# Tail of a ViT tower kernel: output store by chunks, MoE pair sums and routing order on VectorE

A Trainium2 kernel in raw Bass, reviewed for correctness before it was run.

## The reference

~~~python
import numpy as np
import jax
import jax.numpy as jnp
def _softmax(x, axis=-1):
    return jax.nn.softmax(x, axis=axis)
def _gelu(x):
    return jax.nn.gelu(x, approximate=True)
def _silu(x):
    return jax.nn.silu(x)
def _sigmoid(x):
    return jax.nn.sigmoid(x)
def _layernorm(x, axis=-1, eps=1e-05):
    m = jnp.mean(x, axis=axis, keepdims=True)
    v = jnp.var(x, axis=axis, keepdims=True)
    return (x - m) / jnp.sqrt(v + eps)
def _scatter_add(tgt, idx, src, axis=0):
    return tgt.at[idx].add(src)
def _segment_sum(src, seg, n):
    return jax.ops.segment_sum(src, seg, n)
kernel_name = 'mk_vit_tower_d1_tok_img256_r4_5933b8'
def setup_inputs(seed: int=0):
    np.random.seed(seed)
    _w = jnp.asarray
    def _rec_inputs():
        import jax
        import jax.numpy as jnp
        _rk = jax.random.key(seed)
        x = -0.0003702 + 0.999946 * jax.random.normal(jax.random.fold_in(_rk, 1), (64, 1, 96, 96), jnp.float32)
        return x
    x = _rec_inputs()
    def _L0_tok_setup():
        import jax, jax.numpy as jnp
        import numpy as np
        PH, PW = (64, 25)
        SH, SW = (64, 12)
        def _unfold(x, ph, pw, sh, sw):
            B, C, H, W = x.shape
            nh = (H - ph) // sh + 1
            nw = (W - pw) // sw + 1
            rows = jnp.arange(nh)[:, None] * sh + jnp.arange(ph)[None, :]
            cols = jnp.arange(nw)[:, None] * sw + jnp.arange(pw)[None, :]
            p = x[:, :, rows, :]
            p = p[:, :, :, :, cols]
            p = jnp.transpose(p, (0, 2, 4, 1, 3, 5))
            return p.reshape(B, nh * nw, C * ph * pw)
        key = jax.random.key(seed)
        kx, kw = jax.random.split(key, 2)
        x = jax.random.normal(kx, (64, 1, 64, 1000), dtype=jnp.float32)
        in_dim = 1 * PH * PW
        weight = jax.random.normal(kw, (in_dim, 64), dtype=jnp.float32) / np.sqrt(in_dim).astype(np.float32)
        bias = jnp.zeros((64,), dtype=jnp.float32)
        return {'x': x, 'weight': weight, 'bias': bias}
    _L0_tok_all = _L0_tok_setup()
    _L0_tok_in = {k: v for k, v in _L0_tok_all.items() if k in ('weight', 'bias')}
    del _L0_tok_all
    def _L0_attn_setup():
        import jax, jax.numpy as jnp
        import numpy as np
        SEQ_LEN = 512
        EMBED_DIM = 64
        BATCH = 8
        LN_EPS = 1e-05
        def _layernorm(x, g, b):
            mu = jnp.mean(x, axis=-1, keepdims=True)
            var = jnp.mean(jnp.square(x - mu), axis=-1, keepdims=True)
            return (x - mu) * jax.lax.rsqrt(var + LN_EPS) * g + b
        key = jax.random.key(seed)
        ks = jax.random.split(key, 8)
        C = EMBED_DIM
        x = jax.random.normal(ks[0], (BATCH, SEQ_LEN, C), dtype=jnp.float32)
        qkv_w = jax.random.normal(ks[1], (C, 3 * C), dtype=jnp.float32) * 0.02
        qkv_b = jnp.zeros((3 * C,), dtype=jnp.float32)
        proj_w = jax.random.normal(ks[2], (C, C), dtype=jnp.float32) * 0.02
        proj_b = jnp.zeros((C,), dtype=jnp.float32)
        ln1_g = jnp.ones((C,), dtype=jnp.float32)
        ln1_b = jnp.zeros((C,), dtype=jnp.float32)
        ln2_g = jnp.ones((C,), dtype=jnp.float32)
        ln2_b = jnp.zeros((C,), dtype=jnp.float32)
        bias_table = jax.random.truncated_normal(ks[3], -2.0, 2.0, (2 * SEQ_LEN - 1,), dtype=jnp.float32) * 0.02
        scale = jnp.asarray(1.0 / np.sqrt(C), dtype=jnp.float32)
        return {'x': x, 'ln1_g': ln1_g, 'ln1_b': ln1_b, 'qkv_w': qkv_w, 'qkv_b': qkv_b, 'bias_table': bias_table, 'scale': scale, 'proj_w': proj_w, 'proj_b': proj_b, 'ln2_g': ln2_g, 'ln2_b': ln2_b}
    _L0_attn_all = _L0_attn_setup()
    _L0_attn_in = {k: v for k, v in _L0_attn_all.items() if k in ('ln1_g', 'ln1_b', 'qkv_w', 'qkv_b', 'bias_table', 'scale', 'proj_w', 'proj_b', 'ln2_g', 'ln2_b')}
    del _L0_attn_all
    def _L0_ffn_setup():
        import jax, jax.numpy as jnp
        import numpy as np
        D_MODEL = 64
        N_EXPERTS = 16
        HIDDEN = 128
        SCALE = 0.02
        key = jax.random.key(seed)
        ks = jax.random.split(key, 5)
        x = jax.random.normal(ks[0], (4, 2048, D_MODEL), dtype=jnp.float32)
        gate_w = jax.random.normal(ks[1], (D_MODEL, N_EXPERTS), dtype=jnp.float32) * SCALE
        gate_b = jnp.zeros((N_EXPERTS,), dtype=jnp.float32)
        w1 = jax.random.normal(ks[2], (N_EXPERTS, D_MODEL, HIDDEN), dtype=jnp.float32) * SCALE
        w2 = jax.random.normal(ks[3], (N_EXPERTS, D_MODEL, HIDDEN), dtype=jnp.float32) * SCALE
        w3 = jax.random.normal(ks[4], (N_EXPERTS, HIDDEN, D_MODEL), dtype=jnp.float32) * SCALE
        return {'x': x, 'gate_w': gate_w, 'gate_b': gate_b, 'w1': w1, 'w2': w2, 'w3': w3}
    _L0_ffn_all = _L0_ffn_setup()
    _L0_ffn_in = {k: v for k, v in _L0_ffn_all.items() if k in ('gate_w', 'gate_b', 'w1', 'w2', 'w3')}
    del _L0_ffn_all
    return {'x': x, 'L0_tok_weight': _L0_tok_in['weight'], 'L0_tok_bias': _L0_tok_in['bias'], 'L0_attn_ln1_g': _L0_attn_in['ln1_g'], 'L0_attn_ln1_b': _L0_attn_in['ln1_b'], 'L0_attn_qkv_w': _L0_attn_in['qkv_w'], 'L0_attn_qkv_b': _L0_attn_in['qkv_b'], 'L0_attn_bias_table': _L0_attn_in['bias_table'], 'L0_attn_scale': _L0_attn_in['scale'], 'L0_attn_proj_w': _L0_attn_in['proj_w'], 'L0_attn_proj_b': _L0_attn_in['proj_b'], 'L0_attn_ln2_g': _L0_attn_in['ln2_g'], 'L0_attn_ln2_b': _L0_attn_in['ln2_b'], 'L0_ffn_gate_w': _L0_ffn_in['gate_w'], 'L0_ffn_gate_b': _L0_ffn_in['gate_b'], 'L0_ffn_w1': _L0_ffn_in['w1'], 'L0_ffn_w2': _L0_ffn_in['w2'], 'L0_ffn_w3': _L0_ffn_in['w3']}
def reference(x, L0_tok_weight, L0_tok_bias, L0_attn_ln1_g, L0_attn_ln1_b, L0_attn_qkv_w, L0_attn_qkv_b, L0_attn_bias_table, L0_attn_scale, L0_attn_proj_w, L0_attn_proj_b, L0_attn_ln2_g, L0_attn_ln2_b, L0_ffn_gate_w, L0_ffn_gate_b, L0_ffn_w1, L0_ffn_w2, L0_ffn_w3):
    import jax
    import jax.numpy as jnp
    def _L0_tok_ref(x, weight, bias):
        import jax, jax.numpy as jnp
        import numpy as np
        PH, PW = (64, 25)
        SH, SW = (64, 12)
        def _unfold(x, ph, pw, sh, sw):
            B, C, H, W = x.shape
            nh = (H - ph) // sh + 1
            nw = (W - pw) // sw + 1
            rows = jnp.arange(nh)[:, None] * sh + jnp.arange(ph)[None, :]
            cols = jnp.arange(nw)[:, None] * sw + jnp.arange(pw)[None, :]
            p = x[:, :, rows, :]
            p = p[:, :, :, :, cols]
            p = jnp.transpose(p, (0, 2, 4, 1, 3, 5))
            return p.reshape(B, nh * nw, C * ph * pw)
        p = _unfold(x, PH, PW, SH, SW)
        return jax.nn.gelu(jnp.einsum('bnk,kd->bnd', p, weight) + bias, approximate=False)
    def _L0_attn_ref(x, ln1_g, ln1_b, qkv_w, qkv_b, bias_table, scale, proj_w, proj_b, ln2_g, ln2_b):
        import jax, jax.numpy as jnp
        import numpy as np
        SEQ_LEN = 512
        EMBED_DIM = 64
        BATCH = 8
        LN_EPS = 1e-05
        def _layernorm(x, g, b):
            mu = jnp.mean(x, axis=-1, keepdims=True)
            var = jnp.mean(jnp.square(x - mu), axis=-1, keepdims=True)
            return (x - mu) * jax.lax.rsqrt(var + LN_EPS) * g + b
        B, N, C = x.shape
        h = _layernorm(x, ln1_g, ln1_b)
        qkv = h @ qkv_w + qkv_b
        q, k, v = jnp.split(qkv, 3, axis=-1)
        coords = jnp.arange(N)
        rel_idx = coords[None, :] - coords[:, None] + (N - 1)
        rel_bias = bias_table[rel_idx]
        attn = jnp.einsum('bnc,bmc->bnm', q, k) + rel_bias
        attn = jax.nn.softmax(attn, axis=-1) * scale
        out = jnp.einsum('bnm,bmc->bnc', attn, v)
        out = out @ proj_w + proj_b
        out = _layernorm(out, ln2_g, ln2_b)
        return out
    def _L0_ffn_ref(x, gate_w, gate_b, w1, w2, w3):
        import jax, jax.numpy as jnp
        import numpy as np
        D_MODEL = 64
        N_EXPERTS = 16
        HIDDEN = 128
        SCALE = 0.02
        n_experts = w1.shape[0]
        logits = jnp.einsum('bsd,de->bse', x, gate_w) + gate_b
        probs = jax.nn.softmax(logits, axis=-1)
        top_probs, top_idx = jax.lax.top_k(probs, 2)
        top_probs = top_probs / jnp.sum(top_probs, axis=-1, keepdims=True)
        dispatch = jnp.sum(jax.nn.one_hot(top_idx, n_experts, dtype=x.dtype) * top_probs[..., None], axis=-2)
        h1 = jnp.einsum('bsd,edh->bseh', x, w1)
        h2 = jnp.einsum('bsd,edh->bseh', x, w2)
        hidden = jax.nn.silu(h1) * h2
        expert_out = jnp.einsum('bseh,eho->bseo', hidden, w3)
        return jnp.einsum('bseo,bse->bso', expert_out, dispatch)
    h = _L0_tok_ref(x, L0_tok_weight, L0_tok_bias)
    h = h + _L0_attn_ref(_layernorm(h, axis=-1), L0_attn_ln1_g, L0_attn_ln1_b, L0_attn_qkv_w, L0_attn_qkv_b, L0_attn_bias_table, L0_attn_scale, L0_attn_proj_w, L0_attn_proj_b, L0_attn_ln2_g, L0_attn_ln2_b)
    h = h + _L0_ffn_ref(_layernorm(h, axis=-1), L0_ffn_gate_w, L0_ffn_gate_b, L0_ffn_w1, L0_ffn_w2, L0_ffn_w3)
    return h
_drawn_inputs = setup_inputs
def setup_inputs(seed=0):
    import zlib
    import numpy as np
    out = dict(_drawn_inputs(seed))
    spreads = {'L0_tok_bias': (0.0, 0.1),
     'L0_attn_ln1_g': (1.0, 0.6),
     'L0_attn_ln1_b': (0.0, 0.8),
     'L0_attn_qkv_b': (0.0, 0.455),
     'L0_attn_proj_b': (0.0, 0.1),
     'L0_attn_ln2_g': (1.0, 0.2),
     'L0_attn_ln2_b': (0.0, 0.1),
     'L0_ffn_gate_b': (0.0, 0.8)}
    factors = {'L0_attn_qkv_w': 4.601,
     'L0_attn_bias_table': 8.0,
     'L0_attn_proj_w': 2.842,
     'L0_ffn_gate_w': 8.0,
     'L0_ffn_w1': 8.0,
     'L0_ffn_w2': 8.0,
     'L0_ffn_w3': 8.0}
    for name, (base, spread) in spreads.items():
        noise = np.random.default_rng([zlib.crc32(name.encode()), seed]).standard_normal(out[name].shape)
        drawn = base * np.exp(spread * noise) if base else spread * noise
        out[name] = jnp.asarray(drawn.astype(out[name].dtype))
    for name, factor in factors.items():
        out[name] = (out[name] * factor).astype(out[name].dtype)
    return out
~~~

## The kernel before

This version passed the check below.

~~~python
from contextlib import ExitStack
import concourse.bass as bass
from concourse import mybir
ALU = mybir.AluOpType
ACT = mybir.ActivationFunctionType
F32 = mybir.dt.float32
F32R = mybir.dt.float32r
U32 = mybir.dt.uint32
AX_X = mybir.AxisListType.X
IMAGES, SIDE = 64, 96
PH, PW, STRIDE = 64, 25, 12
SEQ = (SIDE - PW) // STRIDE + 1
C = 64
COLS = STRIDE * (SEQ - 1) + PW
HCOLS = (COLS + 1) // 2
HSTEP = STRIDE // 2
TAPS = (PW + 1) // 2
TILE_IMAGES = 16
TOK = TILE_IMAGES * SEQ
TILES = IMAGES // TILE_IMAGES
CHUNK = 2
CHUNKS = TILES // CHUNK
CTOK = CHUNK * TOK
ALL = TILES * TOK
MASKED = -1.0e30
EXPERTS, HIDDEN, TOP = 16, 128, 2
GROUP = 4
EPS = 1e-5
FFN_COLS = 2 * GROUP * HIDDEN + GROUP * C
WARM = 11
FOLD_TAP = 8
F = (2, 3, 5, 2)
KEEP, KEEP1 = 12, 2
ROUND = (6, 8, 10, 10)
RING = 8
PRING = 4
DOWN_AFTER = (3, 5, 7, 9, 11, 13, 15, 15)
WEIGH_AFTER = (8, 9, 10, 11, 12, 13, 15, 15)
SUMMED = EXPERTS // 2 - 2
SMALL, SMALL_COLS = {}, 0
for _name, _rows, _n in (("tokb", 128, 1), ("ln1_b", C, 1), ("ln1_g", C, 1), ("scale", TOK, 1), ("qkv", C + 1, 3 * C),
                         ("proj", C + 1, C), ("ln2_g", C + 1, C), ("ln2_b", TOK, C), ("rel", TOK, SEQ),
                         ("gate_w", 128, EXPERTS), ("gate_b", 1, EXPERTS)):
    SMALL[_name] = (_rows, SMALL_COLS, _n)
    SMALL_COLS += _n
def vit_tower(nc, img_in, tokw_in, small_in, ffn_in, out):
    with ExitStack() as ctx:
        def sb(name, shape, dt=F32):
            return ctx.enter_context(nc.sbuf_tensor(name, shape, dt))
        def bank(name):
            return ctx.enter_context(nc.psum_tensor(name, [128, 512], F32))
        def sem(name):
            return ctx.enter_context(nc.semaphore(name))
        ps_a = [bank(f"ps_a{c}") for c in range(CHUNKS)]
        ps_b = [bank(f"ps_b{c}") for c in range(CHUNKS)]
        ps_c = [bank(f"ps_c{c}") for c in range(CHUNKS)]
        ps_p = bank("ps_p")
        ps_d = bank("ps_d")
        ps_y = ps_b + [ps_d, ps_p]
        ps_o = [ps_p, ps_d]
        img = sb("img", [128, IMAGES, HCOLS])
        tokw = sb("tokw", [128, TAPS, C])
        small = sb("small", [128, SMALL_COLS])
        warm = sb("warm", [128, 512], mybir.dt.bfloat16)
        ident = sb("ident", [128, 128])
        fold2 = sb("fold2", [128, C])
        half_neg = sb("half_neg", [128, TILES])
        lnL = sb("lnL", [C + 1, C + 1])
        wT = sb("wT", [C, 3, C + 1])
        G = sb("G", [C + 1, C + 1])
        projm = sb("projm", [C + 1, 1])
        projX = sb("projX", [C + 1, 2 * C])
        VW = sb("VW", [C + 1, 2 * C])
        relmask = sb("relmask", [TOK, TOK])
        ones_row = sb("ones_row", [1, TOK])
        iota16 = sb("iota16", [TOK, EXPERTS])
        gT = sb("gT", [128, CHUNKS, TOK])
        h0b = sb("h0b", [TOK, TILES, C])
        y = sb("y", [TOK, TILES, C])
        yT = sb("yT", [C + 1, ALL])
        Z = sb("Z", [C + 1, ALL])
        V = sb("V", [TOK + 1, TILES, 2 * C])
        P = sb("P", [TOK, TILES, TOK + 1])
        PT = sb("PT", [TOK + 1, TILES, TOK])
        h1 = sb("h1", [TOK, TILES, C])
        x3 = sb("x3", [TOK, TILES, 2, C])
        xs = sb("xs", [128, ALL], F32R)
        stats = sb("stats", [TOK, 3, TILES, 6])
        mv = sb("mv", [TOK, 3, TILES, 2])
        ve = sb("ve", [TOK, 3, TILES])
        rstd = sb("rstd", [TOK, 3, TILES])
        nmax = sb("nmax", [TOK, TILES])
        eps_sum2 = sb("eps_sum2", [TOK, TILES])
        top8 = sb("top8", [TOK, TILES, 8])
        idx8 = sb("idx8", [TOK, TILES, 8], U32)
        gap = sb("gap", [TOK, TILES])
        tnh = sb("tnh", [TOK, TILES])
        wtop = sb("wtop", [TOK, TILES, TOP])
        hot = sb("hot", [TOK, TILES, TOP, EXPERTS])
        disp = sb("disp", [TOK, TILES, EXPERTS])
        dT = sb("dT", [EXPERTS, ALL])
        D = sb("D", [128, EXPERTS // 2, ALL])
        ffn = sb("ffn", [128, EXPERTS // GROUP, FFN_COLS])
        whi = sb("whi", [128, 2, EXPERTS, HIDDEN], F32R)
        wlo = sb("wlo", [128, 2, EXPERTS, HIDDEN], F32R)
        sil = sb("sil", [HIDDEN, RING, ALL])
        hid = sb("hid", [HIDDEN, RING, ALL])
        prod = sb("prod", [128, PRING, ALL])
        acc = sb("acc", [128, 2, ALL])
        res = sb("res", [TOK, TILES, C])
        def part(name):
            rows, c0, n = SMALL[name]
            return small[0:rows, c0:c0 + n]
        tokb, lnb, g1col, qkvR, projR, g2row, b2row, scale_c, rel_rows, gate_w2, gate_row = (
            part(n) for n in ("tokb", "ln1_b", "ln1_g", "qkv", "proj", "ln2_g", "ln2_b", "scale", "rel",
                              "gate_w", "gate_b"))
        def raw12(e):
            return ffn[:, e // GROUP, 0:2 * GROUP * HIDDEN].rearrange(
                "p (i e h) -> p i e h", i=2, e=GROUP)[:, :, e % GROUP, :]
        def w3_of(e):
            c0 = 2 * GROUP * HIDDEN + (e % GROUP) * C
            return ffn[:, e // GROUP, c0:c0 + C]
        s_tokw, s_small, s_out = sem("s_tokw"), sem("s_small"), sem("s_out")
        s_img = [sem(f"s_img{t}") for t in range(TILES)]
        s_ffn = [sem(f"s_ffn{g}") for g in range(EXPERTS // GROUP)]
        warm_ready = sem("warm_ready")
        pool_const = sem("pool_const")
        ident_ready = sem("ident_ready")
        mask_ready = sem("mask_ready")
        half_ready = sem("half_ready")
        ones_ready = sem("ones_ready")
        fold_ready = sem("fold_ready")
        lnL_ready = sem("lnL_ready")
        projX_ready = sem("projX_ready")
        wT_psum, wT_ready = sem("wT_psum"), sem("wT_ready")
        GV_psum, GV_ready = sem("GV_psum"), sem("GV_ready")
        conv_done, gelu_done, h0_done = sem("conv_done"), sem("gelu_done"), sem("h0_done")
        ve_ready, rstd_ready = sem("ve_ready"), sem("rstd_ready")
        h0b_ready = sem("h0b_ready")
        y_ready, yT_psum, yT_ready = sem("y_ready"), sem("yT_psum"), sem("yT_ready")
        Z_psum, Z_ready, V_psum, V_ready = sem("Z_psum"), sem("Z_ready"), sem("V_psum"), sem("V_ready")
        score_done, max_ready, exp_done = sem("score_done"), sem("max_ready"), sem("exp_done")
        PT_psum, PT_ready = sem("PT_psum"), sem("PT_ready")
        attn_done, h1_ready, x3_ready = sem("attn_done"), sem("h1_ready"), sem("x3_ready")
        xT_psum, xs_round, xs_ready = sem("xT_psum"), sem("xs_round"), sem("xs_ready")
        logit_done, gap_ready, tanh_done = sem("logit_done"), sem("gap_ready"), sem("tanh_done")
        disp_ready, dT_psum, dT_ready = sem("disp_ready"), sem("dT_psum"), sem("dT_ready")
        s_D = [sem(f"s_D{p}") for p in range(EXPERTS // 2)]
        whi_ready, wlo_ready = sem("whi_ready"), sem("wlo_ready")
        up1_done, up2_done, silu_done, hid_ready = sem("up1_done"), sem("up2_done"), sem("silu_done"), sem("hid_ready")
        down_done, prod_ready, acc_done = sem("down_done"), sem("prod_ready"), sem("acc_done")
        res_psum, res_ready = sem("res_psum"), sem("res_ready")
        dve_step = sem("dve_step")
        pool_step = sem("pool_step")
        out_dst = out.rearrange("(t i) n d -> (i n) t d", t=TILES)
        block = ctx.enter_context(nc.Block())
        @block.sync
        def _(sp):
            sp.dma_start(tokw[:], tokw_in).then_inc(s_tokw, 16)
            for t in range(TILES):
                b = slice(t * TILE_IMAGES, (t + 1) * TILE_IMAGES)
                sp.dma_start(img[:, b, :], img_in[t]).then_inc(s_img[t], 16)
                if t == CHUNK - 1:
                    sp.dma_start(small[:], small_in).then_inc(s_small, 16)
            for g in range(EXPERTS // GROUP):
                sp.dma_start(ffn[:, g, :], ffn_in[g]).then_inc(s_ffn[g], 16)
            sp.wait_ge(dT_ready, 1)
            for p in range(EXPERTS // 2):
                two_rows = dT[2 * p:2 * p + 2, :].rearrange("e (a n) -> e a n", a=1).to_broadcast([2, C, ALL])
                sp.dma_start(D[:, p, :], two_rows).then_inc(s_D[p], 16)
            sp.wait_ge(res_ready, CHUNKS)
            sp.dma_start(out_dst, res[:]).then_inc(s_out, 16)
            sp.wait_ge(s_out, 16)
        @block.gpsimd
        def _(pool):
            n_step = [0]
            def link(ins):
                n_step[0] += 1
                ins.then_inc(pool_step, 1)
                pool.wait_ge(pool_step, n_step[0])
            nc.gpsimd.memset(half_neg[:], -0.5).then_inc(half_ready, 1)
            link(nc.gpsimd.memset(ident[:], 0.0))
            nc.gpsimd.affine_select(out=ident[:], in_=ident[:], compare_op=ALU.not_equal, fill=1.0, base=0,
                                    pattern=[[-1, 128]], channel_multiplier=1).then_inc(ident_ready, 1)
            nc.gpsimd.memset(ones_row[:], 1.0).then_inc(ones_ready, 1)
            pool.wait_ge(s_small, 16)
            rel_b = rel_rows.rearrange("p (a j) -> p a j", a=1).to_broadcast([TOK, TILE_IMAGES, SEQ])
            mask3 = relmask[:].rearrange("p (b j) -> p b j", j=SEQ)
            link(nc.gpsimd.affine_select(out=mask3, in_=rel_b, compare_op=ALU.is_ge, fill=MASKED, base=0,
                                         pattern=[[-SEQ, TILE_IMAGES], [0, SEQ]], channel_multiplier=1))
            nc.gpsimd.affine_select(out=mask3, in_=mask3, compare_op=ALU.is_ge, fill=MASKED, base=SEQ - 1,
                                    pattern=[[SEQ, TILE_IMAGES], [0, SEQ]], channel_multiplier=-1
                                    ).then_inc(mask_ready, 1)
            nc.gpsimd.iota(iota16[:], pattern=[[1, EXPERTS]], base=0, channel_multiplier=0,
                           allow_small_or_imprecise_dtypes=True).then_inc(pool_const, 1)
            def low_part(e):
                pool.wait_ge(whi_ready, e + 1)
                nc.gpsimd.tensor_tensor(wlo[:, :, e, :], raw12(e), whi[:, :, e, :].bitcast(F32),
                                        ALU.subtract).then_inc(wlo_ready, 1)
            def power(k, c, n):
                pool.wait_ge(ve_ready, n)
                t = slice(c * CHUNK, (c + 1) * CHUNK)
                nc.gpsimd.tensor_tensor(rstd[:, k, t], ve[:, k, t], half_neg[0:TOK, t],
                                        ALU.pow).then_inc(rstd_ready, 1)
            def add_pair(p):
                pool.wait_ge(prod_ready, p + 1)
                if p >= 2:
                    pool.wait_ge(acc_done, p - 1)
                before = prod[:, 0, :] if p == 1 else acc[:, (p - 1) % 2, :]
                nc.gpsimd.tensor_tensor(acc[:, p % 2, :], before, prod[:, p % PRING, :], ALU.add).then_inc(acc_done, 1)
            for n, (k, c) in enumerate(LN_ORDER):
                power(k, c, n + 1)
                for e in range(LOW_AFTER[n], LOW_AFTER[n + 1]):
                    low_part(e)
            for p in range(1, SUMMED):
                add_pair(p)
        @block.scalar
        def _(act):
            nc.scalar.preload_act_table(ACT.Gelu)
            act.wait_ge(s_small, 16)
            def round_weights(experts):
                for e in experts:
                    if e % GROUP == 0:
                        act.wait_ge(s_ffn[e // GROUP], 16)
                    nc.scalar.copy(whi[:, :, e, :], raw12(e)).then_inc(whi_ready, 1)
            for c in range(CHUNKS):
                act.wait_ge(conv_done, c + 1)
                nc.scalar.activation(gT[:, c, :], ps_a[c][:, 0:TOK], ACT.Gelu, bias=tokb
                                     ).then_inc(gelu_done, 1)
                if c == 0:
                    round_weights(range(0, ROUND[0]))
            nc.scalar.preload_act_table(ACT.Exp)
            round_weights(range(ROUND[0], ROUND[1]))
            for c in range(CHUNKS):
                t0 = c * CHUNK
                act.wait_ge(max_ready, c + 1)
                for t in range(CHUNK):
                    nc.scalar.activation(P[:, t0 + t, 0:TOK], ps_c[c][0:TOK, t * TOK:(t + 1) * TOK], ACT.Exp,
                                         bias=nmax[:, t0 + t:t0 + t + 1],
                                         accum_out=P[:, t0 + t, TOK:TOK + 1]).then_inc(exp_done, 1)
                act.wait_ge(V_psum, c + 1)
                nc.scalar.copy(V[0:TOK, t0:t0 + CHUNK, :], ps_b[c][0:TOK, 0:CHUNK * 2 * C].rearrange(
                    "p (t n) -> p t n", t=CHUNK)).then_inc(V_ready, 1)
                round_weights(range(ROUND[1 + c], ROUND[2 + c]))
            nc.scalar.preload_act_table(ACT.Silu)
            round_weights(range(ROUND[3], EXPERTS))
            for c in range(CHUNKS):
                act.wait_ge(xT_psum, c + 1)
                nc.scalar.copy(xs[:, c * CTOK:(c + 1) * CTOK], ps_b[c][:, 0:CTOK]).then_inc(xs_round, 1)
            for e in range(EXPERTS):
                act.wait_ge(up1_done, e + 1)
                if e >= RING:
                    act.wait_ge(hid_ready, e - RING + 1)
                nc.scalar.activation(sil[:, e % RING, :], ps_c[e % 2][:, 0:ALL], ACT.Silu).then_inc(silu_done, 1)
                if e == 2:
                    act.wait_ge(gap_ready, 1)
                    nc.scalar.activation(tnh[:], gap[:], ACT.Tanh, scale=0.5).then_inc(tanh_done, 1)
        @block.vector
        def _(dve):
            n_step = [0]
            def step(*instructions):
                for ins in instructions:
                    n_step[0] += 1
                    ins.then_inc(dve_step, 1)
            def caught_up():
                dve.wait_ge(dve_step, n_step[0])
            def link(*instructions):
                step(*instructions)
                caught_up()
            nc.vector.memset(warm[:], 0.0).then_inc(warm_ready, 1)
            nc.vector.memset(lnL[C:C + 1, 0:C], 0.0).then_inc(lnL_ready, 1)
            nc.vector.memset(lnL[C:C + 1, C:C + 1], 1.0).then_inc(lnL_ready, 1)
            nc.vector.memset(yT[C:C + 1, :], 1.0).then_inc(lnL_ready, 1)
            dve.wait_ge(ident_ready, 1)
            nc.vector.tensor_tensor(fold2[:], ident[:, 0:C], ident[:, C:128], ALU.add).then_inc(fold_ready, 1)
            dve.wait_ge(s_small, 16)
            nc.vector.tensor_copy(lnL[0:C, C:C + 1], lnb).then_inc(lnL_ready, 1)
            nc.vector.tensor_scalar(lnL[0:C, 0:C], ident[0:C, 0:C], g1col, None, ALU.mult
                                    ).then_inc(lnL_ready, 1)
            link(nc.vector.tensor_reduce(projm[:], projR, AX_X, ALU.add))
            link(nc.vector.tensor_scalar(projm[:], projm[:], 1.0 / C, None, ALU.mult))
            link(nc.vector.tensor_scalar(projX[:, 0:C], projR, projm[:, 0:1], None, ALU.subtract))
            nc.vector.tensor_tensor(projX[:, C:2 * C], projX[:, 0:C], g2row, ALU.mult).then_inc(projX_ready, 1)
            dve.wait_ge(wT_psum, 1)
            nc.vector.tensor_copy(wT[:], ps_p[0:C, 0:3 * (C + 1)].rearrange("p (i n) -> p i n", i=3)
                                  ).then_inc(wT_ready, 1)
            dve.wait_ge(GV_psum, 1)
            nc.vector.tensor_copy(G[:], ps_d[0:C + 1, 0:C + 1]).then_inc(GV_ready, 1)
            nc.vector.tensor_scalar(VW[:], ps_d[0:C + 1, 128:128 + 2 * C], scale_c[0:C + 1, :], None, ALU.mult
                                    ).then_inc(GV_ready, 1)
            nc.vector.tensor_copy(V[TOK:TOK + 1, :, :], projX[C:C + 1, :].rearrange("p (a n) -> p a n", a=1)
                                  .to_broadcast([1, TILES, 2 * C])).then_inc(GV_ready, 1)
            def bn(sources, k, c):
                t0 = c * CHUNK
                link(*[nc.vector.bn_stats(stats[:, k, t0 + t, :], sources[t]) for t in range(CHUNK)])
                link(*[nc.vector.bn_aggr(mv[:, k, t0 + t, :], stats[:, k, t0 + t, :]) for t in range(CHUNK)])
            def normal_stats(k, c, sources, mul, add):
                t0 = c * CHUNK
                bn(sources, k, c)
                nc.vector.tensor_scalar(ve[:, k, t0:t0 + CHUNK], mv[:, k, t0:t0 + CHUNK, 1], mul, add,
                                        ALU.mult, ALU.add).then_inc(ve_ready, 1)
            def h0_of(c):
                return [ps_a[c][0:TOK, 128 + t * C:128 + (t + 1) * C] for t in range(CHUNK)]
            def stats_in(c):
                dve.wait_ge(h0_done, c + 1)
                h0 = h0_of(c)
                normal_stats(0, c, h0, 1.0 + EPS, EPS * EPS)
                for t in range(CHUNK):
                    nc.vector.tensor_tensor(h0b[:, c * CHUNK + t, :], h0[t], b2row, ALU.add).then_inc(h0b_ready, 1)
            def norm_in(c):
                dve.wait_ge(rstd_ready, LN_ORDER.index((0, c)) + 1)
                for t in range(CHUNK):
                    g = c * CHUNK + t
                    nc.vector.tensor_scalar(y[:, g, :], h0_of(c)[t], mv[:, 0, g, 0:1], rstd[:, 0, g:g + 1],
                                            ALU.subtract, ALU.mult).then_inc(y_ready, 1)
            def copy_yT(c):
                dve.wait_ge(yT_psum, c + 1)
                nc.vector.tensor_copy(yT[0:C, c * CTOK:(c + 1) * CTOK], ps_a[c][0:C, 256:256 + CTOK]
                                      ).then_inc(yT_ready, 1)
            def copy_Z(c):
                dve.wait_ge(Z_psum, c + 1)
                nc.vector.tensor_copy(Z[:, c * CTOK:(c + 1) * CTOK], ps_a[c][0:C + 1, 0:CTOK]).then_inc(Z_ready, 1)
            def row_max(c):
                t0 = c * CHUNK
                dve.wait_ge(score_done, c + 1)
                nc.vector.tensor_reduce(nmax[:, t0:t0 + CHUNK],
                                        ps_c[c][0:TOK, 0:CTOK].rearrange("p (t m) -> p t m", t=CHUNK),
                                        AX_X, ALU.max, negate=True).then_inc(max_ready, 1)
            def square_sums(c):
                t = slice(c * CHUNK, (c + 1) * CHUNK)
                dve.wait_ge(exp_done, CHUNK * (c + 1))
                step(nc.vector.scalar_tensor_tensor(eps_sum2[:, t], P[:, t, TOK], EPS, P[:, t, TOK],
                                                    ALU.mult, ALU.mult))
            def copy_PT(c):
                t0 = c * CHUNK
                dve.wait_ge(PT_psum, c + 1)
                nc.vector.tensor_copy(PT[:, t0:t0 + CHUNK, :], ps_a[c][0:TOK + 1, 0:CTOK].rearrange(
                    "p (t m) -> p t m", t=CHUNK)).then_inc(PT_ready, 1)
            def attn_of(c):
                return [ps_o[c][0:TOK, t * 2 * C:t * 2 * C + 2 * C] for t in range(CHUNK)]
            def stats_out(c):
                dve.wait_ge(attn_done, c + 1)
                t0 = c * CHUNK
                bn([v[:, 0:C] for v in attn_of(c)], 1, c)
                nc.vector.tensor_tensor(ve[:, 1, t0:t0 + CHUNK], mv[:, 1, t0:t0 + CHUNK, 1],
                                        eps_sum2[:, t0:t0 + CHUNK], ALU.add).then_inc(ve_ready, 1)
            def residual(c):
                t0 = c * CHUNK
                dve.wait_ge(h0b_ready, CHUNK * (c + 1))
                dve.wait_ge(rstd_ready, LN_ORDER.index((1, c)) + 1)
                step(*[nc.vector.scalar_tensor_tensor(h1[:, t0 + t, :], attn_of(c)[t][:, C:2 * C],
                                                      rstd[:, 1, t0 + t:t0 + t + 1], h0b[:, t0 + t, :],
                                                      ALU.mult, ALU.add) for t in range(CHUNK)])
            def stats_x(c):
                t0 = c * CHUNK
                caught_up()
                normal_stats(2, c, [h1[:, t0 + t, :] for t in range(CHUNK)], 1.0, EPS)
            def norm_x(c):
                dve.wait_ge(rstd_ready, LN_ORDER.index((2, c)) + 1)
                for t in range(CHUNK):
                    g = c * CHUNK + t
                    nc.vector.tensor_scalar(x3[:, g, :, :], h1[:, g:g + 1, :].to_broadcast([TOK, 2, C]),
                                            mv[:, 2, g, 0:1], rstd[:, 2, g:g + 1], ALU.subtract, ALU.mult
                                            ).then_inc(x3_ready, 1)
            def split_x(c):
                cols = slice(c * CTOK, (c + 1) * CTOK)
                dve.wait_ge(xs_round, c + 1)
                nc.vector.tensor_tensor(xs[C:128, cols], ps_b[c][C:128, 0:CTOK], xs[C:128, cols].bitcast(F32),
                                        ALU.subtract).then_inc(xs_ready, 1)
            stats_in(0)
            norm_in(0)
            copy_yT(0)
            stats_in(1)
            copy_Z(0)
            norm_in(1)
            row_max(0)
            copy_yT(1)
            square_sums(0)
            copy_Z(1)
            copy_PT(0)
            row_max(1)
            stats_out(0)
            square_sums(1)
            copy_PT(1)
            residual(0)
            stats_out(1)
            stats_x(0)
            residual(1)
            stats_x(1)
            norm_x(0)
            norm_x(1)
            split_x(0)
            split_x(1)
            def hidden(e):
                dve.wait_ge(silu_done, e + 1)
                dve.wait_ge(up2_done, e + 1)
                if e >= RING:
                    dve.wait_ge(down_done, (e - RING) // 2 + 1)
                nc.vector.tensor_tensor(hid[:, e % RING, :], ps_a[e % 2][:, 0:ALL], sil[:, e % RING, :], ALU.mult
                                        ).then_inc(hid_ready, 1)
            def weigh(p):
                dve.wait_ge(down_done, p + 1)
                dve.wait_ge(s_D[p], 16)
                if p >= PRING:
                    dve.wait_ge(acc_done, max(p - PRING, 1))
                nc.vector.tensor_tensor(prod[:, p % PRING, :], ps_y[p % 4][:, 0:ALL], D[:, p, :], ALU.mult
                                        ).then_inc(prod_ready, 1)
            hidden(0)
            dve.wait_ge(logit_done, 1)
            lg = ps_p[0:TOK, 0:TILES * EXPERTS].rearrange("p (t e) -> p t e", t=TILES)
            link(*[nc.vector.max(top8[:, t, :], lg[:, t, :]) for t in range(TILES)])
            nc.vector.tensor_tensor(gap[:], top8[:, :, 0], top8[:, :, 1], ALU.subtract).then_inc(gap_ready, 1)
            step(*[nc.vector.max_index(idx8[:, t, :], top8[:, t, :], lg[:, t, :]) for t in range(TILES)])
            hidden(1)
            caught_up()
            dve.wait_ge(pool_const, 1)
            step(*[nc.vector.tensor_tensor(
                hot[:, :, k, :],
                iota16[:].rearrange("p (a e) -> p a e", a=1).to_broadcast([TOK, TILES, EXPERTS]),
                idx8[:, :, k:k + 1].to_broadcast([TOK, TILES, EXPERTS]), ALU.is_equal) for k in range(TOP)])
            dve.wait_ge(tanh_done, 1)
            step(nc.vector.tensor_scalar(wtop[:, :, 0], tnh[:], 0.5, 0.5, ALU.mult, ALU.add),
                 nc.vector.tensor_scalar(wtop[:, :, 1], tnh[:], -0.5, 0.5, ALU.mult, ALU.add))
            hidden(2)
            caught_up()
            step(*[nc.vector.tensor_tensor(hot[:, :, k, :], hot[:, :, k, :],
                                           wtop[:, :, k:k + 1].to_broadcast([TOK, TILES, EXPERTS]), ALU.mult)
                   for k in range(TOP)])
            hidden(3)
            caught_up()
            nc.vector.tensor_tensor(disp[:], hot[:, :, 0, :], hot[:, :, 1, :], ALU.add).then_inc(disp_ready, 1)
            hidden(4)
            hidden(5)
            dve.wait_ge(dT_psum, 1)
            nc.vector.tensor_copy(dT[:], ps_p[0:EXPERTS, 0:ALL]).then_inc(dT_ready, 1)
            for e in range(6, EXPERTS):
                hidden(e)
                for p in pairs_after(e, WEIGH_AFTER):
                    weigh(p)
            for c in range(CHUNKS):
                t0 = c * CHUNK
                dve.wait_ge(res_psum, c + 1)
                nc.vector.tensor_tensor(res[:, t0:t0 + CHUNK, :],
                                        ps_c[c][0:TOK, 0:CHUNK * C].rearrange("p (t d) -> p t d", t=CHUNK),
                                        h1[:, t0:t0 + CHUNK, :], ALU.add).then_inc(res_ready, 1)
        @block.tensor
        def _(pe):
            mm = nc.tensor.matmul
            def keep_clock(n, free_bank, columns=512):
                for _ in range(n):
                    mm(free_bank[:, 0:columns], warm[:, 0:128], warm[:, 0:columns], start=True, stop=True)
            pe.wait_ge(warm_ready, 1)
            keep_clock(WARM, ps_b[1])
            def fold_maps():
                pe.wait_ge(lnL_ready, 5)
                for i in range(3):
                    last = mm(ps_p[0:C, i * (C + 1):(i + 1) * (C + 1)], qkvR[:, i * C:(i + 1) * C], lnL[:],
                              start=True, stop=True)
                last.then_inc(wT_psum, 1)
            def join_maps():
                pe.wait_ge(wT_ready, 1)
                pe.wait_ge(projX_ready, 1)
                mm(ps_d[0:C + 1, 0:C + 1], wT[:, 0, :], wT[:, 1, :], start=True, stop=True)
                mm(ps_d[0:C + 1, 128:128 + 2 * C], wT[:, 2, :], projX[0:C, :], start=True, stop=True
                   ).then_inc(GV_psum, 1)
            def conv(c, taps):
                if taps[0] == 0:
                    for t in range(CHUNK):
                        pe.wait_ge(s_img[c * CHUNK + t], 16)
                for j in taps:
                    k = 128 if j < TAPS - 1 else C
                    for t in range(CHUNK):
                        b0 = (c * CHUNK + t) * TILE_IMAGES
                        patch = img[0:k, b0:b0 + TILE_IMAGES, j:j + HSTEP * (SEQ - 1) + 1:HSTEP]
                        last = mm(ps_a[c][t * C:(t + 1) * C, 0:TOK].rearrange("p (b n) -> p b n", n=SEQ),
                                  tokw[0:k, j, :], patch, start=(j == 0), stop=(j == TAPS - 1))
                if taps[-1] == TAPS - 1:
                    last.then_inc(conv_done, 1)
            def to_tokens(c):
                pe.wait_ge(gelu_done, c + 1)
                nc.tensor.transpose(ps_a[c][0:TOK, 128:256], gT[:, c, :], ident[:]).then_inc(h0_done, 1)
            def y_to_T(c):
                pe.wait_ge(y_ready, CHUNK * (c + 1))
                for t in range(CHUNK):
                    last = nc.tensor.transpose(ps_a[c][0:C, 256 + t * TOK:256 + (t + 1) * TOK],
                                               y[:, c * CHUNK + t, :], ident[0:TOK, 0:TOK])
                last.then_inc(yT_psum, 1)
            def project(c):
                cols = slice(c * CTOK, (c + 1) * CTOK)
                pe.wait_ge(yT_ready, c + 1)
                mm(ps_a[c][0:C + 1, 0:CTOK], G[:], yT[:, cols], start=True, stop=True).then_inc(Z_psum, 1)
            def values(c):
                for t in range(CHUNK):
                    tok = slice(c * CTOK + t * TOK, c * CTOK + (t + 1) * TOK)
                    last = mm(ps_b[c][0:TOK, t * 2 * C:(t + 1) * 2 * C], yT[:, tok], VW[:], start=True, stop=True)
                last.then_inc(V_psum, 1)
            def scores(c):
                pe.wait_ge(Z_ready, c + 1)
                for t in range(CHUNK):
                    tok = slice(c * CTOK + t * TOK, c * CTOK + (t + 1) * TOK)
                    last = mm(ps_c[c][0:TOK, t * TOK:(t + 1) * TOK], Z[:, tok], yT[:, tok],
                              start=False, stop=(t == CHUNK - 1), skip_group_check=True)
                last.then_inc(score_done, 1)
            def P_to_T(c):
                pe.wait_ge(exp_done, CHUNK * (c + 1))
                for t in range(CHUNK):
                    last = nc.tensor.transpose(ps_a[c][0:TOK + 1, t * TOK:(t + 1) * TOK], P[:, c * CHUNK + t, :],
                                               ident[0:TOK, 0:TOK])
                last.then_inc(PT_psum, 1)
            def attend(c):
                pe.wait_ge(PT_ready, c + 1)
                pe.wait_ge(V_ready, c + 1)
                for t in range(CHUNK):
                    last = mm(ps_o[c][0:TOK, t * 2 * C:(t + 1) * 2 * C], PT[:, c * CHUNK + t, :],
                              V[:, c * CHUNK + t, :], start=True, stop=True)
                last.then_inc(attn_done, 1)
            def x_to_T(c):
                pe.wait_ge(x3_ready, CHUNK * (c + 1))
                for t in range(CHUNK):
                    last = nc.tensor.transpose(ps_b[c][:, t * TOK:(t + 1) * TOK],
                                               x3[:, c * CHUNK + t, :, :].rearrange("p a d -> p (a d)"),
                                               ident[0:TOK, 0:TOK])
                last.then_inc(xT_psum, 1)
            pe.wait_ge(s_tokw, 16)
            conv(0, range(FOLD_TAP))
            fold_maps()
            conv(0, range(FOLD_TAP, TAPS))
            join_maps()
            conv(1, range(3))
            to_tokens(0)
            conv(1, range(3, TAPS))
            pe.wait_ge(GV_ready, 3)
            y_to_T(0)
            to_tokens(1)
            pe.wait_ge(mask_ready, 1)
            for c in range(CHUNKS):
                two = relmask[:].rearrange("p (a m) -> p a m", a=1).to_broadcast([TOK, CHUNK, TOK])
                mm(ps_c[c][0:TOK, 0:CTOK].rearrange("p (t m) -> p t m", t=CHUNK), ident[0:TOK, 0:TOK], two,
                   start=True, stop=False, skip_group_check=True)
            project(0)
            values(0)
            keep_clock(F[0], ps_d, 256)
            scores(0)
            keep_clock(F[1], ps_d, 256)
            y_to_T(1)
            keep_clock(F[2], ps_d, 256)
            project(1)
            P_to_T(0)
            keep_clock(F[3], ps_d, 256)
            scores(1)
            attend(0)
            values(1)
            P_to_T(1)
            attend(1)
            keep_clock(KEEP, ps_c[0])
            x_to_T(0)
            keep_clock(KEEP1, ps_c[0])
            x_to_T(1)
            def logits(c):
                if c == 0:
                    gate_b4 = gate_row.rearrange("p (a e) -> p a e", a=1).to_broadcast([1, TILES, EXPERTS])
                    mm(ps_p[0:TOK, 0:TILES * EXPERTS].rearrange("p (t e) -> p t e", t=TILES), ones_row[:], gate_b4,
                       start=True, stop=False, skip_group_check=True)
                for t in range(c * CHUNK, (c + 1) * CHUNK):
                    last = mm(ps_p[0:TOK, t * EXPERTS:(t + 1) * EXPERTS],
                              xs[:, t * TOK:(t + 1) * TOK].bitcast(F32), gate_w2,
                              start=False, stop=(t == TILES - 1), skip_group_check=True)
                if c == CHUNKS - 1:
                    last.then_inc(logit_done, 1)
            def up(i, e, dst, done, cols=slice(0, ALL)):
                pe.wait_ge(whi_ready, e + 1)
                pe.wait_ge(wlo_ready, e + 1)
                mm(dst[:, cols], whi[:, i, e, :], xs[:, cols], start=True, stop=False)
                last = mm(dst[:, cols], wlo[:, i, e, :], xs[:, cols], start=False, stop=True)
                if cols.stop == ALL:
                    last.then_inc(done, 1)
            def up1(e):
                if e >= 2:
                    pe.wait_ge(silu_done, e - 1)
                up(0, e, ps_c[e % 2], up1_done)
            def up2(e):
                if e >= 2:
                    pe.wait_ge(hid_ready, e - 1)
                up(1, e, ps_a[e % 2], up2_done)
            def down(p):
                pe.wait_ge(s_ffn[2 * p // GROUP], 16)
                pe.wait_ge(hid_ready, 2 * p + 2)
                if p >= 4:
                    pe.wait_ge(prod_ready, p - 3)
                if p == 3:
                    pe.wait_ge(dT_ready, 1)
                for h in range(2):
                    e = 2 * p + h
                    last = mm(ps_y[p % 4][h * C:(h + 1) * C, 0:ALL], w3_of(e), hid[:, e % RING, :],
                              start=True, stop=True)
                last.then_inc(down_done, 1)
            def dispatch_to_T():
                pe.wait_ge(disp_ready, 1)
                for t in range(TILES):
                    last = nc.tensor.transpose(ps_p[0:EXPERTS, t * TOK:(t + 1) * TOK], disp[:, t, :],
                                               ident[0:TOK, 0:TOK])
                last.then_inc(dT_psum, 1)
            pe.wait_ge(ones_ready, 1)
            for c in range(CHUNKS):
                cols = slice(c * CTOK, (c + 1) * CTOK)
                pe.wait_ge(xs_ready, c + 1)
                if c == 0:
                    logits(c)
                up(0, 0, ps_c[0], up1_done, cols)
                up(0, 1, ps_c[1], up1_done, cols)
            for e in range(EXPERTS):
                up2(e)
                if e == 0:
                    logits(1)
                if e + 2 < EXPERTS:
                    up1(e + 2)
                if e == 5:
                    dispatch_to_T()
                for p in pairs_after(e):
                    down(p)
            folds = ((acc_done, SUMMED - 1, acc[:, (SUMMED - 1) % 2, :]),
                     (prod_ready, SUMMED + 1, prod[:, SUMMED % PRING, :]),
                     (prod_ready, SUMMED + 2, prod[:, (SUMMED + 1) % PRING, :]))
            pe.wait_ge(fold_ready, 1)
            for i, (done, n, part_sum) in enumerate(folds):
                pe.wait_ge(done, n)
                for t in range(TILES):
                    c, k = divmod(t, CHUNK)
                    last = mm(ps_c[c][0:TOK, k * C:(k + 1) * C], part_sum[:, t * TOK:(t + 1) * TOK], fold2[:],
                              start=(i == 0 and k == 0), stop=(i == len(folds) - 1 and k == CHUNK - 1),
                              skip_group_check=True)
                    if i == len(folds) - 1 and k == CHUNK - 1:
                        last.then_inc(res_psum, 1)
def pairs_after(e, when=DOWN_AFTER):
    return [p for p, at in enumerate(when) if at == e]
LN_ORDER = [(0, 0), (0, 1), (1, 0), (1, 1), (2, 0), (2, 1)]
LOW_AFTER = [0, 3, 9, 9, 9, 10, EXPERTS]
_OUT = (IMAGES, SEQ, C)
def kernel(**inputs):
    import numpy as np
    from concourse import bacc
    from concourse.bass_utils import run_bass_kernel_spmd
    a = {k.replace("L0_", ""): np.asarray(v) for k, v in inputs.items()}
    def by_parity(v):
        odd = np.concatenate([v[..., 1::2], np.zeros_like(v[..., :1])], axis=-1)
        return v[..., 0::2], odd
    rows = a["x"][:, 0, 0:PH, 0:COLS].reshape(TILES, TILE_IMAGES, PH, COLS).transpose(0, 2, 1, 3)
    img = np.concatenate(by_parity(rows), axis=1)
    taps = a["tok_weight"].reshape(PH, PW, C).transpose(0, 2, 1)
    tokw = np.concatenate(by_parity(taps), axis=0).transpose(0, 2, 1)
    table = a["attn_bias_table"]
    rel = np.stack([table[SEQ - 1 - i:2 * SEQ - 1 - i] for i in range(SEQ)])
    pieces = {
        "tokb": np.tile(a["tok_bias"], 2)[:, None],
        "ln1_b": a["attn_ln1_b"][:, None],
        "ln1_g": a["attn_ln1_g"][:, None],
        "scale": np.broadcast_to(a["attn_scale"], (TOK, 1)),
        "qkv": np.concatenate([a["attn_qkv_w"], a["attn_qkv_b"][None]]),
        "proj": np.concatenate([a["attn_proj_w"], a["attn_proj_b"][None]]),
        "ln2_g": np.broadcast_to(a["attn_ln2_g"], (C + 1, C)),
        "ln2_b": np.broadcast_to(a["attn_ln2_b"], (TOK, C)),
        "rel": np.tile(rel, (TILE_IMAGES, 1)),
        "gate_w": np.tile(a["ffn_gate_w"], (2, 1)),
        "gate_b": a["ffn_gate_b"][None],
    }
    small = np.zeros((128, SMALL_COLS), np.float32)
    for name, (n, c0, cols) in SMALL.items():
        small[0:n, c0:c0 + cols] = pieces[name]
    groups = EXPERTS // GROUP
    up = np.stack([a["ffn_w1"], a["ffn_w2"]]).reshape(2, groups, GROUP, C, HIDDEN).transpose(1, 3, 0, 2, 4)
    up = np.tile(up.reshape(groups, C, 2 * GROUP * HIDDEN), (1, 2, 1))
    down = a["ffn_w3"].reshape(groups, GROUP, HIDDEN, C).transpose(0, 2, 1, 3).reshape(groups, HIDDEN, GROUP * C)
    ffn = np.concatenate([up, down], axis=2)
    nc = bacc.Bacc("TRN2", target_bir_lowering=False, num_devices=1)
    arrays, args = {}, []
    for name, v in (("img", img), ("tokw", tokw), ("small", small), ("ffn", ffn)):
        arrays[f"in_{name}"] = np.ascontiguousarray(v)
        args.append(nc.dram_tensor(f"in_{name}", v.shape, F32, kind="ExternalInput").ap())
    args.append(nc.dram_tensor("out_dram", _OUT, F32, kind="ExternalOutput").ap())
    vit_tower(nc, *args)
    r = run_bass_kernel_spmd(nc, [arrays], core_ids=[0])
    return r.results[0]["out_dram"]
~~~

## The change

The change shortens the end of the kernel. The result is stored one chunk at a time, so the first half of the output can leave while VectorE still adds the residual of the second half. VectorE folds pair 6 into the running expert sum itself, so TensorE has two partial sums to fold at the end and not three. In the routing section, `hidden(1)` now sits between the `max` instructions and the subtraction that reads them, which hides the wait on `dve_step`.

~~~diff
--- before.py
+++ after.py
@@ -167,11 +167,11 @@
             sp.wait_ge(dT_ready, 1)
             for p in range(EXPERTS // 2):
                 two_rows = dT[2 * p:2 * p + 2, :].rearrange("e (a n) -> e a n", a=1).to_broadcast([2, C, ALL])
                 sp.dma_start(D[:, p, :], two_rows).then_inc(s_D[p], 16)
-            sp.wait_ge(res_ready, CHUNKS)
-            sp.dma_start(out_dst, res[:]).then_inc(s_out, 16)
-            sp.wait_ge(s_out, 16)
+            sp.wait_ge(res_ready, 1)
+            sp.dma_start(out_dst[:, 0:CHUNK, :], res[:, 0:CHUNK, :]).then_inc(s_out, 16)
+            sp.wait_ge(s_out, CHUNKS * 16)
         @block.gpsimd
         def _(pool):
             n_step = [0]
             def link(ins):
@@ -407,12 +407,13 @@
                                         ).then_inc(prod_ready, 1)
             hidden(0)
             dve.wait_ge(logit_done, 1)
             lg = ps_p[0:TOK, 0:TILES * EXPERTS].rearrange("p (t e) -> p t e", t=TILES)
-            link(*[nc.vector.max(top8[:, t, :], lg[:, t, :]) for t in range(TILES)])
+            step(*[nc.vector.max(top8[:, t, :], lg[:, t, :]) for t in range(TILES)])
+            hidden(1)
+            caught_up()
             nc.vector.tensor_tensor(gap[:], top8[:, :, 0], top8[:, :, 1], ALU.subtract).then_inc(gap_ready, 1)
             step(*[nc.vector.max_index(idx8[:, t, :], top8[:, t, :], lg[:, t, :]) for t in range(TILES)])
-            hidden(1)
             caught_up()
             dve.wait_ge(pool_const, 1)
             step(*[nc.vector.tensor_tensor(
                 hot[:, :, k, :],
@@ -436,8 +437,13 @@
             for e in range(6, EXPERTS):
                 hidden(e)
                 for p in pairs_after(e, WEIGH_AFTER):
                     weigh(p)
+                    if p == SUMMED:
+                        dve.wait_ge(acc_done, SUMMED - 1)
+                        dve.wait_ge(prod_ready, SUMMED + 1)
+                        nc.vector.tensor_tensor(acc[:, SUMMED % 2, :], acc[:, (SUMMED - 1) % 2, :],
+                                                prod[:, SUMMED % PRING, :], ALU.add).then_inc(acc_done, 1)
             for c in range(CHUNKS):
                 t0 = c * CHUNK
                 dve.wait_ge(res_psum, c + 1)
                 nc.vector.tensor_tensor(res[:, t0:t0 + CHUNK, :],
@@ -617,10 +623,9 @@
                 if e == 5:
                     dispatch_to_T()
                 for p in pairs_after(e):
                     down(p)
-            folds = ((acc_done, SUMMED - 1, acc[:, (SUMMED - 1) % 2, :]),
-                     (prod_ready, SUMMED + 1, prod[:, SUMMED % PRING, :]),
+            folds = ((acc_done, SUMMED, acc[:, SUMMED % 2, :]),
                      (prod_ready, SUMMED + 2, prod[:, (SUMMED + 1) % PRING, :]))
             pe.wait_ge(fold_ready, 1)
             for i, (done, n, part_sum) in enumerate(folds):
                 pe.wait_ge(done, n)
~~~

## The check

The check is the build for the chip, then a run in the instruction-level simulator with its race detector on. The run must end, and the outputs must be finite and agree with the reference within bounds. The ways it can end:

A. it passes
B. a data race: two accesses to the same memory (SBUF, PSUM or DRAM) that nothing orders, a PSUM bank conflict among them
C. a semaphore race: a wait that different increments can meet, or an increment or clear that is not ordered with a wait and can change what the wait sees
D. deadlock or hang: instructions wait on each other for ever, whether the build finds the cycle, the simulator stops, or the run times out
E. NaN or inf turns up in an output or on the way
F. wrong values: finite, but they differ from the reference by more than the check allows
G. a read of memory that was never written or still holds another tile's data, or an access out of bounds
H. the build refuses the kernel: no space, an operand or instruction that the hardware rules do not allow, or a check of the builder such as low-precision accumulation
I. the chip stops the program with an error

## The review, before the run

Constants: SEQ = 6, TOK = 96, TILES = 4, CHUNK = 2, CHUNKS = 2, SUMMED = 6, PRING = 4.

**Output store (`s_out`, `res`, `out`).** The old code issued one store of all of `res` and waited for 16. The new code waits `res_ready` ≥ 1, issues `sp.dma_start(out_dst[:, 0:CHUNK, :], res[:, 0:CHUNK, :]).then_inc(s_out, 16)`, then runs `sp.wait_ge(s_out, CHUNKS * 16)`, which needs 32.

The increments of `s_out` can be counted over all five engine blocks. The sync block has this one store. The scalar block is unchanged, ends with the Silu loop and issues no DMA. The gpsimd block ends with `add_pair`, and the vector and tensor blocks issue no DMA. No other line names `s_out`.

The Trainium skill's page "DMA: Bandwidth & Descriptors" says that an increment of 16 reaches exactly 16 however many SDMA engines take part. One store therefore brings `s_out` to 16, and nothing can supply the other 16. The sync engine waits for ever.

The same omission leaves `res[:, 2:4, :]` unstored, so images 32 to 63 of `out` are never written. The run never ends, so that would not be seen first. The wait is written for a store per chunk, but the store of the second chunk is on no queue. This place deserves the least trust.

**First store against VectorE.** The store reads tiles 0 and 1 after `res_ready` = 1. VectorE then writes tiles 2 and 3 of `res`. The bytes are disjoint, so there is no race.

**`acc` and `acc_done`.**
- Pool runs `add_pair` for p = 1..5. The last one reads `acc[0]`, writes `acc[1]` and brings `acc_done` to 5.
- VectorE waits `acc_done` ≥ 5 before it reads `acc[1]` and overwrites `acc[0]`, so Pool's read of `acc[0]` has finished.
- Its own increment makes 6. Pool's largest wait is 4, at p = 5, and the increments of the two engines are ordered by that wait of 5. There is no semaphore race.
- TensorE waits for 6 and reads `acc[:, SUMMED % 2, :]`, slot 0, which is the slot VectorE wrote.

**`prod`.** The new add reads slot 6 % 4 = 2 after `prod_ready` ≥ 7, so the same-engine read after write is guarded. `weigh(7)` writes slot 3, last read by `add_pair(3)`, and waits `acc_done` ≥ 3. TensorE then reads slot (6 + 1) % 4 = 3 after `prod_ready` ≥ 8. Pairs 0 to 5, 6 and 7 are each counted once.

**Folds into `ps_c`.** There are two parts. `start` is set at i = 0, k = 0 of each bank. The k = 1 matmul finds its bits clear and overwrites, and i = 1 accumulates. `res_psum` is incremented twice, as the VectorE loop expects. The last Silu reads of `ps_c` precede these writes through `hid_ready` ≥ 16 in `down(7)`.

**Routing order.** `step(max…)`, `hidden(1)`, `caught_up()` still puts a wait between the writes of `top8` and the subtraction. `hidden(1)` needs `silu_done` ≥ 2 and `up2_done` ≥ 2. ScalarE waits for `gap_ready` only after the Silu of e = 2, and `up2(1)` has no wait on `hid_ready`, so no cycle arises. `max_index` is followed by `caught_up()` before `idx8` is read. `ps_p` is not overwritten until `dispatch_to_T`, which waits `disp_ready`.

**Shapes, build, numerics.** The sliced DRAM and SBUF patterns agree at [96, 2, 64]. The new add has both SBUF inputs and its output at partition 0 in fp32. The association of the sum changes only by rounding. No buffer was added.

Chances: A 2%, B 1%, C 1%, D 93%, E 0.5%, F 0.5%, G 1%, H 0.5%, I 0.5%.
Forecast: D

## The result

The version deadlocked.

~~~text
DeadlockException: Deadlock detected!
simulate(): machine quiescent with 5 timeline(s) still parked — deadlock:
  core 0 I-850: parked on SemWait { wait: SyncWait { sync_type: semaphore, id: 102, ant_name: Some("s_out"), wait_mode: sem_ge_imm, wait_value: Some(32), wait_reg: None }, receive_overhead_ns: 0 }
  core 0 I-856: parked on SemWait { wait: SyncWait { sync_type: semaphore, id: 97, ant_name: Some("barrier_Pool_Activation_PE_DVE_SP_release"), wait_mode: sem_ge_imm, wait_value: Some(1), wait_reg: None }, receive_overhead_ns: 4 }
  core 0 I-858: parked on SemWait { wait: SyncWait { sync_type: semaphore, id: 97, ant_name: Some("barrier_Pool_Activation_PE_DVE_SP_release"), wait_mode: sem_ge_imm, wait_value: Some(1), wait_reg: None }, receive_overhead_ns: 12 }
  core 0 I-860: parked on SemWait { wait: SyncWait { sync_type: semaphore, id: 97, ant_name: Some("barrier_Pool_Activation_PE_DVE_SP_release"), wait_mode: sem_ge_imm, wait_value: Some(1), wait_reg: None }, receive_overhead_ns: 11 }
  core 0 I-864: parked on SemWait { wait: SyncWait { sync_type: semaphore, id: 96, ant_name: Some("barrier_Pool_Activation_PE_DVE_SP_gather"), wait_mode: sem_ge_imm, wait_value: Some(4), wait_reg: None }, receive_overhead_ns: 8 }
  Core 0: SP is stuck at I-850 (UnconditionalBranch, just after kernel.py:172): s_out (Sem102) is 16 and must be >= 32. Everything found on this core that adds to it has run; SP I-72 (DMACopy, kernel.py:172) is the last in program order.
  Core 0: DVE is stuck at I-860 (EventSemaphore, just after kernel.py:449): barrier_Pool_Activation_PE_DVE_SP_release (Sem97) is 0 and must be >= 1. PL I-865 (EventSemaphore) would add 4, but comes 1 instruction after I-864, where PL is stuck.
  Core 0: PL is stuck at I-864 (EventSemaphore, just after kernel.py:210): barrier_Pool_Activation_PE_DVE_SP_gather (Sem96) is 3 and must be >= 4. SP I-861 (Drain, just after kernel.py:172) would add 1, but comes 1 instruction after I-850, where SP is stuck.
  Core 0: ACT is stuck at I-856 (EventSemaphore, just after kernel.py:254): barrier_Pool_Activation_PE_DVE_SP_release (Sem97) is 0 and must be >= 1. PL I-865 (EventSemaphore) would add 4, but comes 1 instruction after I-864, where PL is stuck.
  Core 0: PE is stuck at I-858 (EventSemaphore, just after kernel.py:634): barrier_Pool_Activation_PE_DVE_SP_release (Sem97) is 0 and must be >= 1. PL I-865 (EventSemaphore) would add 4, but comes 1 instruction after I-864, where PL is stuck.
~~~

## The repair

A later version passed the same check. Against the failing version:

~~~diff
--- before.py
+++ after.py
@@ -255,6 +255,8 @@
                 if e == 2:
                     act.wait_ge(gap_ready, 1)
                     nc.scalar.activation(tnh[:], gap[:], ACT.Tanh, scale=0.5).then_inc(tanh_done, 1)
+            act.wait_ge(res_ready, CHUNKS)
+            act.dma_start(out_dst[:, CHUNK:TILES, :], res[:, CHUNK:TILES, :]).then_inc(s_out, 16)
         @block.vector
         def _(dve):
             n_step = [0]
~~~

## Why

The fault is in the sync block. The old code stored all of `res` in one DMA and waited for 16. The new code is:

`sp.wait_ge(res_ready, 1)`
`sp.dma_start(out_dst[:, 0:CHUNK, :], res[:, 0:CHUNK, :]).then_inc(s_out, 16)`
`sp.wait_ge(s_out, CHUNKS * 16)`

CHUNKS is TILES // CHUNK = 4 // 2 = 2, so the wait needs 32. The store above it is the only line in the kernel that increments `s_out`, it is outside any loop, and it adds 16. The wait is written for one store per chunk, but there is no store of `res[:, CHUNK:TILES, :]` on any queue.

The order of events follows from the code and the message.

- SP issues the store and then waits on `s_out` at I-850. The data lands and `s_out` becomes 16, which does not meet the wait, so SP stays parked there.
- The tool says "s_out (Sem102) is 16 and must be >= 32. Everything found on this core that adds to it has run". So this is no cycle: the missing increment does not exist.
- After I-850 in SP's code comes the Drain I-861, which would add 1 to the gather semaphore of the end barrier. SP does not reach it.
- Pool has finished its block and waits at I-864 for gather ≥ 4, with 3 there. Its next instruction, I-865, would add 4 to the release semaphore.
- DVE, ACT and PE have also finished their blocks and wait for that release at I-860, I-856 and I-858.

Four of the five parked lines are therefore consequences. Only SP's line names the cause.

The repair adds two lines at the end of the scalar block: `act.wait_ge(res_ready, CHUNKS)` and a store of `res[:, CHUNK:TILES, :]` with `.then_inc(s_out, 16)`. The store brings `s_out` to 16 + 16 = 32, so SP's wait is met. The wait in front of it holds the store until VectorE has written tiles 2 and 3 of `res`, which it does in the second trip of its last loop.

The new ACT wait closes no cycle. It stands after all the Silu activations in ACT's code. The chain to `res_ready` runs through VectorE, TensorE, Pool's `add_pair` and the loads that SP issues before its own wait on `res_ready`, and it needs from ACT only increments made earlier in ACT's code.

The repair cures the fault. The second store also carries data that was never sent: with `out_dst` arranged as `"(t i) n d -> (i n) t d"`, tiles 2 and 3 are images 32 to 63. Lowering the wait to 16 would have let SP pass with those images unwritten; that variant was not run.

The other edits have nothing to do with the hang. They are the moved `hidden(1)`, the VectorE add into `acc` and the shorter `folds` tuple. VectorE and TensorE reached the end barrier in the failing run, and the repaired version keeps these edits unchanged and passes.

The runs do not settle whether a second store on the sync queue, placed after a wait for `res_ready` of 2, would pass as well. By the count it would meet the wait (not run).

## On a chip

On a chip SP would also wait for ever and the run would end in the execute timeout, since no instruction supplies the second 16. This rests on the code's count of increments and on the Trainium skill's page "Debugging Trainium Hangs", which lists unsatisfiable semaphore waits among the causes of a hang; no chip run is shown.

## The review in hindsight

The review was right in both letter and cause. The deciding step was counting the increments of `s_out` over all five engine blocks instead of judging the sync block alone: "No other line names `s_out`." The tool's statement that everything that adds to the semaphore has run is the same finding.

It also saw that the missing store leaves `res[:, 2:4, :]`, images 32 to 63, out of DRAM, which is why lowering the wait would not have been enough. The repair adds exactly that store, on the ACT queue.

Its clearances of `acc`, `prod`, the folds and the routing order agree with the later pass, in which those lines stand unchanged. It did not say that the other four engines would park at the end barrier, but the forecast did not need it.

## What to carry to other kernels

When one DMA is split into parts, list every store, add up the increments, and compare the sum with the final wait; search every engine's block, because the parts may be issued from different queues. Check also that the slices of the parts together cover the whole tensor. In a deadlock report with several parked engines, look first for the one whose semaphore has no increment left to come, since waits at the end barrier can be mere consequences of it.
